# A change to a kernel

A Trainium2 kernel in raw Bass. Each change is traced through the code before it is run; then its result is given, and at the end why.

## The inputs

From the reference program:

~~~python
kernel_name = 'mk_xattn_seq_d4_seqx_r8_248a11'
~~~

The reference program's inputs, by name, type and shape:

~~~text
x: float32 [8, 128, 128]
ctx_2048: float32 [8, 128, 256]
mask_S_fk1: float32 [128]
mask_S_fk0: float32 [128]
L0_xattn_wq: float32 [128, 128]
L0_xattn_wk: float32 [256, 32]
L0_xattn_wv: float32 [256, 32]
L0_xattn_wo: float32 [128, 128]
L0_xattn_norm_w: float32 [128]
L1_xattn_Wq: float32 [128, 1024]
L1_xattn_Wk: float32 [256, 1024]
L1_xattn_Wv: float32 [256, 1024]
L1_xattn_Wo: float32 [1024, 128]
L1_xattn_bo: float32 [128]
L1_xattn_token_indices_A: int32 [2]
L1_xattn_token_indices_B: int32 [2]
L2_xattn_Wq: float32 [128, 1024]
L2_xattn_Wk: float32 [256, 1024]
L2_xattn_Wv: float32 [256, 1024]
L2_xattn_Wo: float32 [1024, 128]
L2_xattn_bo: float32 [128]
L2_xattn_token_indices_A: int32 [2]
L2_xattn_token_indices_B: int32 [2]
L3_xattn_wq: float32 [128, 128]
L3_xattn_wk: float32 [256, 32]
L3_xattn_wv: float32 [256, 32]
L3_xattn_wo: float32 [128, 128]
L3_xattn_norm_w: float32 [128]
~~~

## The kernel

This version passes the check below.

~~~python
from contextlib import ExitStack
import numpy as np
import concourse.bass as bass
from concourse import mybir
ALU = mybir.AluOpType
ACT = mybir.ActivationFunctionType
F32 = mybir.dt.float32
F32R = mybir.dt.float32r
I32 = mybir.dt.int32
P = 128
B, T, C = 8, 128, 128
S, CT = 128, 256
HEADS = 16
WIDE_D, NARROW_D = 64, 8
KV_HEADS = 4
REP = HEADS // KV_HEADS
INNER = HEADS * WIDE_D
SUPPRESS = 20.0
NARROW_SCALE = float(1.0 / np.sqrt(np.float32(NARROW_D)))
EPS = 1e-5
CC = CT // P
IC = INNER // P
BANK = 512
PAIRS = B // 2
PAIR = 2 * S
NARROW = (0, 3)
LAYER_MASKS = 2 * 2
HUGE = 3.0e38
KV_C = KV_HEADS * NARROW_D
NQ, NO = 0, 2 * C
NARROW_COLS = 4 * C
NK, NV = 0, 2 * CC * C
NARROW_KV = NV + 2 * CC * KV_C
PIECE = CC * BANK
WQ, WO = 0, INNER
QO_COLS = INNER + IC * C
ROWS = [(2 * turn + p, l) for turn in range(2) for l in range(4) for p in range(2)]
JOBS = [(l, 2 * p + b) for p, l in ROWS for b in range(2)]
NJOBS = len(JOBS)
NARROW_JOBS = [n for n, (l, b) in enumerate(JOBS) if l in NARROW]
WIDE_ROWS = [(p, l) for p, l in ROWS if l not in NARROW]
NARROW_ROWS = [(p, l) for p, l in ROWS if l in NARROW]
KV_RING = 3
KD_RING = 2
PROBS_RING = 3
FILLS = {
    -1: ["kn0.0"],
    0: ["vn0"], 1: ["k0.0", "kn1.0"], 2: ["k0.1", "k0.2"], 3: ["k0.3", "v0.0"], 4: ["vn1", "v0.1"],
    5: ["v0.2", "bias"], 6: ["v0.3", "k1.0"], 7: ["k1.1", "k1.2"],
    8: ["k1.3"], 9: ["v1.0"], 10: ["v1.1", "kn0.3"], 11: ["v1.2", "vn2"], 12: ["v1.3", "k2.0"], 13: ["k2.1"],
    14: ["k2.2"], 15: ["k2.3", "v2.0"], 16: ["v2.1", "k3.0"], 17: ["k3.1"], 18: ["v2.2", "k3.2"], 19: ["v2.3"],
    20: ["k3.3"], 21: ["v3.0"], 22: ["v3.1"], 23: ["v3.2", "kn1.3"],
    24: ["v3.3"], 25: ["k4.0", "kn2.0"], 26: ["k4.1", "vn3"], 27: ["k4.2"], 28: ["k4.3"], 29: ["v4.0", "kn3.0"],
    30: ["v4.1", "v4.2"], 31: ["v4.3"], 32: ["k5.0", "k5.1"], 33: ["k5.2"], 34: ["k5.3", "v5.0"], 35: ["v5.1"],
    36: ["v5.2", "v5.3"], 37: ["k6.0"], 38: ["k6.1", "k6.2"], 39: ["k6.3", "v6.0"],
    41: ["v6.1"], 43: ["kn2.3", "v6.2"], 44: ["v6.3"], 45: ["k7.0"], 46: ["k7.1"], 47: ["k7.2"], 48: ["k7.3"],
    50: ["v7.0"], 53: ["v7.1", "kn3.3"], 55: ["v7.2"], 57: ["v7.3"],
}
FILL_ORDER = [name for t in sorted(FILLS) for name in FILLS[t]]
KN_ORDER = [name for name in FILL_ORDER if name.startswith("kn")]
def fill_bank(name):
    return FILL_ORDER.index(name) % 2
def fill_count(name):
    return FILL_ORDER.index(name) // 2 + 1
def job(n):
    return JOBS[n] if 0 <= n < NJOBS else (None, None)
def is_narrow(n):
    return 0 <= n < NJOBS and JOBS[n][0] in NARROW
def is_wide(n):
    return 0 <= n < NJOBS and JOBS[n][0] not in NARROW
def uses(n, h):
    return sum(2 if is_wide(m) else 1 for m in range(n)) + (h + 1 if is_wide(n) else 1)
def narrow_index(n):
    return NARROW_JOBS.index(n)
def build(nc, xT, ctxT, narrow_w, narrow_kv, kv_w, qo_w, small, tokens, outT):
    with ExitStack() as ctx:
        def sb(name, shape, dt=F32):
            return ctx.enter_context(nc.sbuf_tensor(name, shape, dt))
        def sem(name):
            return ctx.enter_context(nc.semaphore(name))
        def pair(name):
            return [sem(f"{name}_{i}") for i in range(2)]
        def bank(name):
            return ctx.enter_context(nc.psum_tensor(name, [P, BANK], F32))
        scores_ps = [bank(f"scores_ps{i}") for i in range(2)]
        pt_ps = [bank(f"pt_ps{i}") for i in range(2)]
        fill_ps = [bank(f"fill_ps{i}") for i in range(2)]
        v_ps, q_ps = bank("v_ps"), bank("q_ps")
        y_ps, qn_ps, ms_ps = v_ps[:, 0:T], q_ps[:, 0:T], q_ps[:, T:T + 2]
        wn = sb("wn", [P, NARROW_COLS])
        wn_hi = sb("wn_hi", [P, NARROW_KV], F32R)
        wn_lo = sb("wn_lo", [P, NARROW_KV], F32R)
        w_qo = sb("w_qo", [P, 2, QO_COLS])
        w_hi = sb("w_hi", [P, 8, PIECE], F32R)
        w_lo = sb("w_lo", [P, 8, PIECE], F32R)
        smalls = sb("smalls", [P, P + REP + 4 + 2 + 1])
        identity = smalls[:, 0:P]
        rep_mask = smalls[:, P:P + REP]
        vec = smalls[:, P + REP:P + REP + 4]
        mask = smalls[:, P + REP + 4:P + REP + 6]
        key_index = smalls[:, P + REP + 6:]
        tok_i = sb("tok_i", [P, LAYER_MASKS, 2], I32)
        tok_f = sb("tok_f", [P, LAYER_MASKS, 4])
        suppress = sb("suppress", [P, 2])
        col_bias = sb("col_bias", [P, 2, S])
        no_bias = sb("no_bias", [P, 1])
        mean_w = sb("mean_w", [P, P])
        half_power = sb("half_power", [P, 1])
        x = sb("x", [P, B, T])
        x_sq = sb("x_sq", [P, 2, T])
        rms = sb("rms", [P, 2])
        inv_rms = sb("inv_rms", [P, 2])
        c_hi = sb("c_hi", [P, PAIRS, CC, PAIR], F32R)
        c_lo = sb("c_lo", [P, PAIRS, CC, PAIR], F32R)
        kT = sb("kT", [P, KV_RING, IC, PAIR])
        v = sb("v", [P, KV_RING, 2, INNER])
        kn_hi = sb("kn_hi", [P, 2, PAIR], F32R)
        kn_lo = sb("kn_lo", [P, 2, PAIR])
        kd_hi = sb("kd_hi", [P, KD_RING, REP, S], F32R)
        kd_lo = sb("kd_lo", [P, KD_RING, REP, S], F32R)
        vn = sb("vn", [P, B, 2, KV_C])
        v_narrow = sb("v_narrow", [P, 2, REP * (P + NARROW_D)])
        qT = sb("qT", [P, IC, T])
        qn_hi = sb("qn_hi", [P, 2, T], F32R)
        qn_lo = sb("qn_lo", [P, 2, T], F32R)
        oT = sb("oT", [P, IC, T])
        probs = sb("probs", [P, PROBS_RING, 2, BANK])
        probsT = sb("probsT", [P, 2, 2, BANK])
        negmax = sb("negmax", [P, 2, 2, 4])
        rowsum = sb("rowsum", [P, 2, 2, 4])
        inv = sb("inv", [P, 2, 2, 4])
        keys_space = [kT[:, i].rearrange("p c t -> p (c t)") for i in range(KV_RING)]
        values_space = [v[:, i].rearrange("p b i -> p (b i)") for i in range(KV_RING)]
        PIECE_SPACE = [keys_space[1], keys_space[1], keys_space[2], keys_space[2],
                       values_space[1], values_space[1], keys_space[2], keys_space[2]]
        piece_in = [PIECE_SPACE[i][:, i % 2 * PIECE:(i % 2 + 1) * PIECE] for i in range(8)]
        CONTEXT_SPACE = [values_space[0], values_space[0], values_space[2], values_space[2]]
        c_in = [CONTEXT_SPACE[p][:, p % 2 * CC * PAIR:(p % 2 + 1) * CC * PAIR].rearrange("p (c t) -> p c t", c=CC)
                for p in range(PAIRS)]
        wn_in = oT[:].rearrange("p c t -> p (c t)")[:, 0:NARROW_KV]
        scratch = qT[:].rearrange("p c t -> p (c t)")
        diagonals = scratch[:, 0:2 * 2 * S].rearrange("p (j s) -> p j s", j=4)
        hits = sb("hits", [P, 2, 2])
        only_a = sb("only_a", [P, 2])
        tokens_loaded, smalls_loaded, qo_loaded = sem("tokens_loaded"), sem("smalls_loaded"), pair("qo_loaded")
        narrow_q_loaded, narrow_o_loaded, narrow_kv_loaded = (
            sem("narrow_q_loaded"), sem("narrow_o_loaded"), sem("narrow_kv_loaded"))
        x_loaded = [sem(f"x_loaded_{p}") for p in range(2)]
        c_loaded = [sem(f"c_loaded_{p}") for p in range(PAIRS)]
        piece_loaded = [sem(f"piece_loaded_{i}") for i in range(8)]
        narrow_hi, narrow_lo, norms_folded = sem("narrow_hi"), sem("narrow_lo"), sem("norms_folded")
        piece_hi = sem("piece_hi")
        piece_lo = [sem("piece_lo_0"), sem("piece_lo_1"), sem("piece_lo_2")]
        c_rounded, c_split = sem("c_rounded"), sem("c_split")
        rest_rounded, rest_split = sem("rest_rounded"), sem("rest_split")
        ones_made, zeros_made, setup_step, diagonals_made, bias_made = (
            sem("ones_made"), sem("zeros_made"), sem("setup_step"), sem("diagonals_made"), sem("bias_made"))
        sq_ready, rms_out, rms_made = sem("sq_ready"), sem("rms_out"), sem("rms_made")
        fill_full, fill_read = pair("fill_full"), pair("fill_read")
        kn_rounded, kn_split, kd_made, vn_made = sem("kn_rounded"), sem("kn_split"), sem("kd_made"), sem("vn_made")
        q_full, q_read = sem("q_full"), sem("q_read")
        qn_hi_made, qn_lo_made = sem("qn_hi_made"), sem("qn_lo_made")
        scores_full, scores_read = pair("scores_full"), pair("scores_read")
        exps_made, inv_made, probs_made = pair("exps_made"), pair("inv_made"), pair("probs_made")
        pt_full, pt_read = pair("pt_full"), pair("pt_read")
        v_full, v_read = sem("v_full"), sem("v_read")
        y_full, y_read = sem("y_full"), sem("y_read")
        out_stored = sem("out_stored")
        HALVES = [(n, h) for n in range(NJOBS + 2) for h in range(2)]
        def valid(o):
            return 0 <= o < 2 * NJOBS
        def late_copy(o):
            return valid(o) and o >= 2 * NJOBS - 8
        block = ctx.enter_context(nc.Block())
        @block.sync
        def _(sp):
            def piece(i):
                sp.dma_start(piece_in[i], kv_w[:, i]).then_inc(piece_loaded[i], 16)
            def context(p):
                sp.dma_start(c_in[p], ctxT[:, :, p * PAIR:(p + 1) * PAIR]).then_inc(c_loaded[p], 16)
            context(0)
            sp.dma_start(x[:, 0:2], xT[:, 0:2 * T].rearrange("c (b t) -> c b t", b=2)).then_inc(x_loaded[0], 16)
            sp.dma_start(wn[:, NQ:NO], narrow_w[:, NQ:NO]).then_inc(narrow_q_loaded, 16)
            sp.dma_start(smalls[:], small).then_inc(smalls_loaded, 16)
            piece(0)
            piece(1)
            context(1)
            sp.dma_start(wn[:, NO:], narrow_w[:, NO:]).then_inc(narrow_o_loaded, 16)
            piece(2)
            piece(3)
            sp.dma_start(x[:, 2:], xT[:, 2 * T:].rearrange("c (b t) -> c b t", b=B - 2)).then_inc(x_loaded[1], 16)
            sp.dma_start(w_qo[:, 0], qo_w[:, 0]).then_inc(qo_loaded[0], 16)
            piece(4)
            piece(5)
            context(2)
            context(3)
            for i in range(6, 8):
                sp.wait_ge(piece_lo[0], 4)
                piece(i)
            sp.dma_start(w_qo[:, 1], qo_w[:, 1]).then_inc(qo_loaded[1], 16)
            for n in range(NJOBS):
                l, b = job(n)
                if l == 3:
                    sp.wait_ge(y_read, n + 1)
                    sp.dma_start(outT[:, b * T:(b + 1) * T], x[:, b, :]).then_inc(out_stored, 16)
            sp.wait_ge(out_stored, 16 * B)
        @block.gpsimd
        def _(pool):
            def split_context(p):
                if p > 1:
                    pool.wait_ge(c_loaded[p], 16)
                    nc.gpsimd.tensor_copy(c_hi[:, p], c_in[p]).then_inc(rest_rounded, 1)
                pool.wait_ge(rest_rounded, p)
                nc.gpsimd.tensor_tensor(c_lo[:, p], c_in[p], c_hi[:, p].bitcast(F32),
                                        ALU.subtract).then_inc(rest_split, 1)
            def diagonal_keys(n, part):
                l, b = job(n)
                name, i = f"kn{b // 2}.{l}", narrow_index(n)
                ring = KN_ORDER.index(name) % 2
                if part == 0:
                    pool.wait_ge(kn_rounded, KN_ORDER.index(name) + 1)
                    if i >= KD_RING:
                        pool.wait_ge(scores_full[1], 2 * NARROW_JOBS[i - KD_RING] + 2)
                else:
                    pool.wait_ge(kn_split, KN_ORDER.index(name) + 1)
                kn, kd = ((kn_hi, kd_hi), (kn_lo, kd_lo))[part]
                keys = kn[:, ring, b % 2 * S:(b % 2 + 1) * S]
                if part == 0:
                    keys = keys.bitcast(F32)
                nc.gpsimd.tensor_tensor(kd[:, i % KD_RING], keys.unsqueeze(1).broadcast_to([P, REP, S]),
                                        rep_mask.unsqueeze(2).broadcast_to([P, REP, S]), ALU.mult
                                        ).then_inc(kd_made, 1)
            def split_keys(name):
                i = KN_ORDER.index(name)
                pool.wait_ge(fill_read[fill_bank(name)], fill_count(name))
                nc.gpsimd.tensor_copy(kn_hi[:, i % 2], kn_lo[:, i % 2]).then_inc(kn_rounded, 1)
                pool.wait_ge(kn_rounded, i + 1)
                nc.gpsimd.tensor_tensor(kn_lo[:, i % 2], kn_lo[:, i % 2], kn_hi[:, i % 2].bitcast(F32), ALU.subtract
                                        ).then_inc(kn_split, 1)
            def narrow_values(n):
                l, b = job(n)
                i, name = narrow_index(n), f"vn{b // 2}"
                pool.wait_ge(fill_read[fill_bank(name)], fill_count(name))
                if i >= 2:
                    m = NARROW_JOBS[i - 2]
                    pool.wait_ge(v_full, uses(m, 1))
                place = v_narrow[:, i % 2].rearrange("p (r s) -> p r s", r=REP)[:, :, 0:P].rearrange(
                    "p r (g q d) -> p r g q d", g=KV_HEADS, q=REP)[:, :, :, 0, :]
                values = vn[:, b, NARROW.index(l)].rearrange("p (g d) -> p g d", g=KV_HEADS)
                nc.gpsimd.tensor_copy(place, values.unsqueeze(1).broadcast_to([P, REP, KV_HEADS, NARROW_D])
                                      ).then_inc(vn_made, 1)
            def inverse_root(n):
                pool.wait_ge(rms_out, narrow_index(n) + 1)
                nc.gpsimd.tensor_tensor(inv_rms[:, n % 2:n % 2 + 1], rms[:, n % 2:n % 2 + 1], half_power[:],
                                        ALU.pow).then_inc(rms_made, 1)
            def square(n):
                l, b = job(n)
                if l == 0:
                    pool.wait_ge(x_loaded[0 if b < 2 else 1], 16)
                else:
                    pool.wait_ge(y_read, JOBS.index((2, b)) + 1)
                if narrow_index(n) >= 2:
                    pool.wait_ge(q_full, uses(NARROW_JOBS[narrow_index(n) - 2], 0))
                nc.gpsimd.tensor_tensor(x_sq[:, n % 2, :], x[:, b, :], x[:, b, :], ALU.mult).then_inc(sq_ready, 1)
            def normalise(o, side):
                pool.wait_ge(inv_made[side], o + 1)
                p4 = probs[:, o % PROBS_RING, side, :].rearrange("p (h k) -> p h k", h=4)
                nc.gpsimd.tensor_tensor(
                    p4, p4, inv[:, o % 2, side, :].unsqueeze(2).broadcast_to([P, 4, S]), ALU.mult,
                ).then_inc(probs_made[side], 1)
            def split_piece(i):
                pool.wait_ge(piece_hi, i + 1)
                nc.gpsimd.tensor_tensor(w_lo[:, i], piece_in[i], w_hi[:, i].bitcast(F32),
                                        ALU.subtract).then_inc(piece_lo[1], 1)
            def keys_half(n):
                return {0: None, 1: None, 2: 1}.get(n, 2 * n - 4)
            def half(o):
                if valid(o):
                    normalise(o, 0)
                    normalise(o, 1)
                for n in NARROW_JOBS:
                    if o == 2 * n - 2 and n > 0:
                        inverse_root(n)
                    if o == 2 * n - 4 and n >= 2:
                        square(n)
                    if o == keys_half(n):
                        if job(n)[1] % 2 == 0:
                            split_keys(f"kn{job(n)[1] // 2}.{job(n)[0]}")
                        diagonal_keys(n, 0)
                    if o == 2 * n - 3 and n >= 2:
                        diagonal_keys(n, 1)
                    if o == 2 * n:
                        narrow_values(n)
                if o in (3, 4):
                    split_piece(o + 1)
                if o == 9:
                    split_context(2)
                if o == 10:
                    split_context(3)
            nc.gpsimd.memset(half_power[:], -0.5)
            nc.gpsimd.memset(mean_w[:], 1.0 / C).then_inc(ones_made, 1)
            nc.gpsimd.memset(v_narrow[:], 0.0).then_inc(zeros_made, 1)
            pool.wait_ge(zeros_made, 1)
            square(0)
            pool.wait_ge(smalls_loaded, 16)
            diagonal_keys(0, 0)
            inverse_root(0)
            diagonal_keys(0, 1)
            square(1)
            diagonal_keys(1, 0)
            diagonal_keys(1, 1)
            split_context(1)
            for n, h in HALVES:
                half(2 * n + h)
        @block.scalar
        def _(act):
            def round_piece(i):
                act.wait_ge(piece_loaded[i], 16)
                nc.scalar.activation(w_hi[:, i], piece_in[i], ACT.Copy).then_inc(piece_hi, 1)
            def fill_out(name):
                bank, count = fill_bank(name), fill_count(name)
                source = fill_ps[bank]
                act.wait_ge(fill_full[bank], count)
                if name.startswith("kn"):
                    i = KN_ORDER.index(name)
                    if i == 0:
                        nc.scalar.activation(kn_hi[:, 0], source[:, 0:PAIR], ACT.Copy).then_inc(kn_rounded, 1)
                        return
                    if i >= 2:
                        before = KN_ORDER[i - 2]
                        last = max(n for n, (l, b) in enumerate(JOBS) if f"kn{b // 2}.{l}" == before)
                        act.wait_ge(kd_made, 2 * narrow_index(last) + 2)
                    nc.scalar.activation(kn_lo[:, i % 2], source[:, 0:PAIR], ACT.Copy).then_inc(fill_read[bank], 1)
                    return
                if name.startswith("vn"):
                    p = int(name[2])
                    nc.scalar.activation(vn[:, 2 * p:2 * p + 2].rearrange("p b l c -> p (b l c)"),
                                         source[:, 0:2 * 2 * KV_C], ACT.Copy).then_inc(fill_read[bank], 1)
                    return
                f, m = int(name[1]), int(name[3])
                if m == 0 and f == 0 and name[0] == "v":
                    act.wait_ge(rest_split, 1)
                if m == 0 and f == 1:
                    act.wait_ge(*((piece_lo[0], 2) if name[0] == "k" else (piece_lo[1], 2)))
                if m == 0 and f == 2:
                    act.wait_ge(*((piece_lo[2], 2) if name[0] == "k" else (rest_split, 3)))
                if name[0] == "k":
                    dst = kT[:, f % KV_RING, 2 * m:2 * m + 2, :].rearrange("p c t -> p (c t)")
                else:
                    dst = v[:, f % KV_RING, m // 2, m % 2 * BANK:(m % 2 + 1) * BANK]
                nc.scalar.activation(dst, source[:], ACT.Copy).then_inc(fill_read[bank], 1)
            def wide_queries(n, h):
                if n == 4:
                    act.wait_ge(bias_made, 1)
                act.wait_ge(q_full, uses(n, h))
                nc.scalar.activation(qT[:, 4 * h:4 * h + 4, :], q_ps[:].rearrange("p (c t) -> p c t", c=4),
                                     ACT.Copy, scale=-WIDE_D ** -0.5).then_inc(q_read, 1)
            def exponentials(o, side):
                act.wait_ge(scores_read[side], o + 1)
                for q in range(4):
                    e = probs[:, o % PROBS_RING, side, q * S:(q + 1) * S]
                    last = nc.scalar.activation(e, e, ACT.Exp, scale=-1.0, bias=negmax[:, o % 2, side, q:q + 1],
                                                accum_out=rowsum[:, o % 2, side, q:q + 1])
                last.then_inc(exps_made[side], 1)
            def half(n, h):
                o = 2 * n + h
                if h == 0 and is_wide(n):
                    wide_queries(n, 1)
                if h == 1 and is_wide(n + 1):
                    wide_queries(n + 1, 0)
                for name in FILLS.get(o - 1, [])[1:]:
                    if name != "bias":
                        fill_out(name)
                if valid(o):
                    exponentials(o, 0)
                if late_copy(o - 2):
                    act.wait_ge(pt_full[1], o - 1)
                    nc.scalar.activation(probsT[:, o % 2, 1, :], pt_ps[1][:], ACT.Copy).then_inc(pt_read[1], 1)
                if valid(o):
                    exponentials(o, 1)
                for name in FILLS.get(o, [])[:1]:
                    fill_out(name)
                if o in (0, 1):
                    round_piece(o + 2)
                if 3 <= o <= 6:
                    round_piece(o + 1)
            act.dma_start(wn_in, narrow_kv).then_inc(narrow_kv_loaded, 16)
            act.dma_start(tok_i[:].rearrange("p l t -> p (l t)"), tokens.broadcast_to([P, 2 * LAYER_MASKS])
                          ).then_inc(tokens_loaded, 16)
            act.wait_ge(c_loaded[0], 16)
            nc.scalar.activation(c_hi[:, 0], c_in[0], ACT.Copy).then_inc(c_rounded, 1)
            fill_out("kn0.0")
            act.wait_ge(narrow_kv_loaded, 16)
            nc.scalar.activation(wn_hi[:], wn_in, ACT.Copy).then_inc(narrow_hi, 1)
            round_piece(0)
            round_piece(1)
            act.wait_ge(c_loaded[1], 16)
            nc.scalar.activation(c_hi[:, 1], c_in[1], ACT.Copy).then_inc(rest_rounded, 1)
            for n, h in HALVES:
                half(n, h)
        @block.vector
        def _(dve):
            steps = [0]
            def setup(ins):
                steps[0] += 1
                ins.then_inc(setup_step, 1)
                dve.wait_ge(setup_step, steps[0])
            def norm_weights():
                for n in range(2):
                    wq = wn[:, NQ + n * C:NQ + (n + 1) * C]
                    nc.vector.tensor_scalar(wq, wq, vec[:, n:n + 1], None, ALU.mult).then_inc(norms_folded, 1)
            def match_tokens():
                dve.wait_ge(tokens_loaded, 16)
                setup(nc.vector.tensor_copy(tok_f[:, :, 0:2], tok_i[:]))
                setup(nc.vector.tensor_scalar(tok_f[:, :, 2:4], tok_f[:, :, 0:2], float(S), None, ALU.add))
                setup(nc.vector.tensor_scalar(tok_f[:], tok_f[:], key_index, None, ALU.is_equal))
                setup(nc.vector.tensor_reduce(hits[:].rearrange("p l m -> p (l m)"), tok_f[:], mybir.AxisListType.X, ALU.max))
                setup(nc.vector.tensor_scalar(only_a[:], hits[:, :, 1], -1.0, 1.0, ALU.mult, ALU.add))
                setup(nc.vector.tensor_tensor(only_a[:], only_a[:], hits[:, :, 0], ALU.mult))
                for j in range(4):
                    on = hits[:, j, 1:2] if j < 2 else only_a[:, j - 2:j - 1]
                    nc.vector.tensor_scalar(diagonals[:, j, :], identity, on, None, ALU.mult).then_inc(diagonals_made, 1)
            def column_bias():
                bank = fill_bank("bias")
                setup(nc.vector.tensor_scalar(suppress[:], mask, -SUPPRESS * C, SUPPRESS * C, ALU.mult, ALU.add))
                dve.wait_ge(fill_full[bank], fill_count("bias"))
                columns = fill_ps[bank][:].rearrange("p (j s) -> p j s", j=4)
                setup(nc.vector.tensor_scalar(col_bias[:], columns[:, 0:2], suppress[:, 1:2], None, ALU.mult))
                setup(nc.vector.scalar_tensor_tensor(
                    out=col_bias[:], in0=columns[:, 2:4], scalar=suppress[:, 0:1], in1=col_bias[:],
                    op0=ALU.mult, op1=ALU.add))
                dve.sem_inc(fill_read[bank], 1)
                dve.sem_inc(bias_made, 1)
            def split_piece(i):
                dve.wait_ge(piece_hi, i + 1)
                nc.vector.tensor_tensor(w_lo[:, i], piece_in[i], w_hi[:, i].bitcast(F32),
                                        ALU.subtract).then_inc(piece_lo[0 if i < 4 else 2], 1)
            def first_keys_rest():
                dve.wait_ge(kn_rounded, 1)
                nc.vector.tensor_tensor(kn_lo[:, 0], fill_ps[fill_bank("kn0.0")][:, 0:PAIR], kn_hi[:, 0].bitcast(F32),
                                        ALU.subtract).then_inc(kn_split, 1)
                dve.wait_ge(kn_split, 1)
                dve.sem_inc(fill_read[fill_bank("kn0.0")], 1)
            def narrow_queries(n):
                use = narrow_index(n) + 1
                dve.wait_ge(q_full, uses(n, 0))
                nc.vector.tensor_scalar(rms[:, n % 2:n % 2 + 1], ms_ps[:, 0:1], EPS, None, ALU.add
                                        ).then_inc(rms_out, 1)
                nc.vector.tensor_scalar(qn_hi[:, n % 2], qn_ps, -NARROW_SCALE, None, ALU.mult).then_inc(qn_hi_made, 1)
                dve.wait_ge(qn_hi_made, use)
                nc.vector.scalar_tensor_tensor(
                    out=qn_lo[:, n % 2], in0=qn_ps, scalar=-NARROW_SCALE, in1=qn_hi[:, n % 2].bitcast(F32),
                    op0=ALU.mult, op1=ALU.subtract).then_inc(qn_lo_made, 1)
                dve.wait_ge(qn_lo_made, use)
                dve.sem_inc(q_read, 1)
            def scores_out(o, side):
                n, h = o // 2, o % 2
                l, b = job(n)
                bias = no_bias[:].broadcast_to([P, S]) if l in NARROW else col_bias[:, l - 1, :]
                scale = inv_rms[:, n % 2:n % 2 + 1] if l in NARROW else 1.0
                if l in NARROW and h == 0 and side == 0:
                    dve.wait_ge(rms_made, narrow_index(n) + 1)
                dve.wait_ge(scores_full[side], o + 1)
                for q in range(4):
                    cols = slice(q * S, (q + 1) * S)
                    last = nc.vector.tensor_tensor_reduce(
                        out=probs[:, o % PROBS_RING, side, cols], in0=scores_ps[side][:, cols], in1=bias, scale=scale,
                        scalar=HUGE, op0=ALU.add, op1=ALU.min, accum_out=negmax[:, o % 2, side, q:q + 1])
                last.then_inc(scores_read[side], 1)
            def inverse_sums(o, side):
                dve.wait_ge(exps_made[side], o + 1)
                nc.vector.reciprocal(inv[:, o % 2, side, :], rowsum[:, o % 2, side, :]).then_inc(inv_made[side], 1)
            def transposes_out(o, side):
                dve.wait_ge(pt_full[side], o + 1)
                nc.vector.tensor_copy(probsT[:, o % 2, side, :], pt_ps[side][:]).then_inc(pt_read[side], 1)
            def outputs_out(n, h):
                dve.wait_ge(v_full, uses(n, h))
                if is_narrow(n):
                    nc.vector.tensor_copy(oT[:, 0, :], v_ps[:, 0:T]).then_inc(v_read, 1)
                else:
                    nc.vector.tensor_copy(oT[:, 4 * h:4 * h + 4, :], v_ps[:].rearrange("p (c q) -> p c q", c=4)
                                          ).then_inc(v_read, 1)
            def add_input(n):
                l, b = job(n)
                dve.wait_ge(y_full, n + 1)
                if l in NARROW:
                    ins = nc.vector.tensor_tensor(x[:, b, :], y_ps, x[:, b, :], ALU.add)
                else:
                    ins = nc.vector.scalar_tensor_tensor(out=x[:, b, :], in0=y_ps, scalar=vec[:, l + 1:l + 2],
                                                         in1=x[:, b, :], op0=ALU.add, op1=ALU.add)
                ins.then_inc(y_read, 1)
            def half(n, h):
                o = 2 * n + h
                if h == 1 and n >= 2:
                    add_input(n - 2)
                if valid(o):
                    scores_out(o, 0)
                if valid(o - 1):
                    inverse_sums(o - 1, 1)
                if valid(o):
                    scores_out(o, 1)
                if valid(o - 3) and (h == 0 or is_wide(n - 1)):
                    outputs_out((o - 3) // 2, (o - 3) % 2)
                if h == 1 and is_narrow(n + 1):
                    narrow_queries(n + 1)
                if valid(o - 2):
                    transposes_out(o - 2, 0)
                    if not late_copy(o - 2):
                        transposes_out(o - 2, 1)
                if o == 0:
                    split_piece(0)
                if valid(o):
                    inverse_sums(o, 0)
                if o in (0, 1, 2):
                    split_piece(o + 1)
                if o == 3:
                    match_tokens()
                if o == 5:
                    column_bias()
                if o in (6, 7):
                    split_piece(o)
            nc.vector.memset(no_bias[:], 0.0)
            dve.wait_ge(smalls_loaded, 16)
            dve.wait_ge(narrow_q_loaded, 16)
            norm_weights()
            first_keys_rest()
            narrow_queries(0)
            dve.wait_ge(c_rounded, 1)
            nc.vector.tensor_tensor(c_lo[:, 0], c_in[0], c_hi[:, 0].bitcast(F32), ALU.subtract).then_inc(c_split, 1)
            dve.wait_ge(narrow_hi, 1)
            nc.vector.tensor_tensor(wn_lo[:], wn_in, wn_hi[:].bitcast(F32), ALU.subtract).then_inc(narrow_lo, 1)
            for n, h in HALVES:
                half(n, h)
        @block.tensor
        def _(pe):
            def three(out, stationary, moving):
                for n, ((a_hi, a_lo), (b_hi, b_lo)) in enumerate(zip(stationary, moving)):
                    nc.tensor.matmul(out, a_hi, b_hi, start=(n == 0), stop=False)
                    nc.tensor.matmul(out, a_lo, b_hi, start=False, stop=False)
                    last = nc.tensor.matmul(out, a_hi, b_lo, start=False, stop=(n == len(moving) - 1))
                return last
            def narrow_parts(first, cols):
                return wn_hi[:, first:first + cols], wn_lo[:, first:first + cols]
            def piece_parts(i, first, cols):
                return w_hi[:, i, first:first + cols], w_lo[:, i, first:first + cols]
            def context_split(p):
                if p == 0:
                    pe.wait_ge(c_split, 1)
                else:
                    pe.wait_ge(rest_split, p)
            def piece_split(i):
                if i < 4:
                    pe.wait_ge(piece_lo[0], i + 1)
                else:
                    pe.wait_ge(piece_lo[i // 2 - 1], i % 2 + 1)
            def project_context(name):
                bank, count = fill_bank(name), fill_count(name)
                out = fill_ps[bank]
                if count > 1:
                    pe.wait_ge(fill_read[bank], count - 1)
                if name == "kn0.0":
                    pe.wait_ge(narrow_kv_loaded, 16)
                    pe.wait_ge(c_loaded[0], 16)
                    for c in range(CC):
                        last = nc.tensor.matmul(out[:, 0:PAIR], wn_in[:, NK + c * C:NK + (c + 1) * C], c_in[0][:, c, :],
                                                start=(c == 0), stop=(c == CC - 1))
                elif name == "bias":
                    pe.wait_ge(diagonals_made, 4)
                    last = nc.tensor.matmul(out[:], mean_w[:], diagonals.rearrange("p j s -> p (j s)"), start=True, stop=True)
                elif name.startswith("kn"):
                    p, n = int(name[2]), NARROW.index(int(name[4]))
                    context_split(p)
                    pe.wait_ge(narrow_lo, 1)
                    last = three(out[:, 0:PAIR], [narrow_parts(NK + (n * CC + c) * C, C) for c in range(CC)],
                                 [(c_hi[:, p, c, :], c_lo[:, p, c, :]) for c in range(CC)])
                elif name.startswith("vn"):
                    p = int(name[2])
                    context_split(p)
                    pe.wait_ge(narrow_lo, 1)
                    for b in range(2):
                        keys = slice(b * S, (b + 1) * S)
                        last = three(out[:, b * 2 * KV_C:(b + 1) * 2 * KV_C],
                                     [(c_hi[:, p, c, keys], c_lo[:, p, c, keys]) for c in range(CC)],
                                     [narrow_parts(NV + c * 2 * KV_C, 2 * KV_C) for c in range(CC)])
                else:
                    f, m = int(name[1]), int(name[3])
                    p, l = WIDE_ROWS[f]
                    context_split(p)
                    first = 4 * (l - 1)
                    if name[0] == "k":
                        piece_split(first + m // 2)
                        for n in range(2):
                            chunk = 2 * m + n
                            last = three(out[:, n * PAIR:(n + 1) * PAIR],
                                         [piece_parts(first + chunk // 4, c * BANK + chunk % 4 * P, P)
                                          for c in range(CC)],
                                         [(c_hi[:, p, c, :], c_lo[:, p, c, :]) for c in range(CC)])
                    else:
                        b, n = m // 2, m % 2
                        piece_split(first + 2 + n)
                        keys = slice(b * S, (b + 1) * S)
                        last = three(out[:], [(c_hi[:, p, c, keys], c_lo[:, p, c, keys]) for c in range(CC)],
                                     [piece_parts(first + 2 + n, c * BANK, BANK) for c in range(CC)])
                last.then_inc(fill_full[bank], 1)
            def queries(n, h):
                l, b = job(n)
                if l in NARROW and h == 1:
                    return
                if n > 0:
                    pe.wait_ge(q_read, uses(n, h) - 1)
                if l in NARROW:
                    pe.wait_ge(sq_ready, narrow_index(n) + 1)
                    first = NQ + NARROW.index(l) * C
                    nc.tensor.matmul(qn_ps, wn[:, first:first + C], x[:, b, :], start=True, stop=True)
                    nc.tensor.matmul(ms_ps, x_sq[:, n % 2, :], mean_w[:, 0:2], start=True, stop=True
                                     ).then_inc(q_full, 1)
                    return
                pe.wait_ge(qo_loaded[l - 1], 16)
                pe.wait_ge(y_read, JOBS.index((l - 1, b)) + 1)
                for c in range(4):
                    first = WQ + (4 * h + c) * P
                    last = nc.tensor.matmul(q_ps[:, c * T:(c + 1) * T], w_qo[:, l - 1, first:first + P], x[:, b, :],
                                            start=True, stop=True)
                last.then_inc(q_full, 1)
            def scores(n, h):
                o = 2 * n + h
                l, b = job(n)
                if o > 0:
                    pe.wait_ge(scores_read[0], o)
                    pe.wait_ge(scores_read[1], o)
                if l in NARROW:
                    i = narrow_index(n)
                    pe.wait_ge(kd_made, 2 * i + 2)
                    pe.wait_ge(qn_lo_made, i + 1)
                    keys_hi, keys_lo = (kd[:, i % KD_RING].rearrange("p r k -> p (r k)") for kd in (kd_hi, kd_lo))
                    for m, (queries_part, keys_part) in enumerate(
                            ((qn_hi, keys_hi), (qn_lo, keys_hi), (qn_hi, keys_lo))):
                        for side in range(2):
                            rows = slice(32 * (2 * h + side), 32 * (2 * h + side) + 32)
                            last = nc.tensor.matmul(scores_ps[side][:], queries_part[rows, n % 2, :],
                                                    keys_part[rows, :], start=(m == 0), stop=(m == 2))
                            if m == 2:
                                last.then_inc(scores_full[side], 1)
                    return
                pe.wait_ge(q_read, uses(n, h))
                f = WIDE_ROWS.index((b // 2, l))
                for m in (2 * h, 2 * h + 1):
                    pe.wait_ge(fill_read[fill_bank(f"k{f}.{m}")], fill_count(f"k{f}.{m}"))
                for c in range(4):
                    for side in range(2):
                        rows = slice(side * WIDE_D, (side + 1) * WIDE_D)
                        last = nc.tensor.matmul(scores_ps[side][:, c * S:(c + 1) * S], qT[rows, 4 * h + c, :],
                                                kT[rows, f % KV_RING, 4 * h + c, b % 2 * S:(b % 2 + 1) * S],
                                                start=True, stop=True)
                        if c == 3:
                            last.then_inc(scores_full[side], 1)
            def transpose_probs(o):
                for side in range(2):
                    pe.wait_ge(probs_made[side], o + 1)
                    if o > 0:
                        pe.wait_ge(pt_read[side], o)
                    for q in range(4):
                        cols = slice(q * S, (q + 1) * S)
                        last = nc.tensor.transpose(pt_ps[side][:, cols], probs[:, o % PROBS_RING, side, cols], identity)
                    last.then_inc(pt_full[side], 1)
            def weighted_values(n, h):
                o = 2 * n + h
                l, b = job(n)
                if l in NARROW and h == 0:
                    return
                if n > 0:
                    pe.wait_ge(v_read, uses(n, h) - 1)
                if n > 0 and (h == 0 or l in NARROW):
                    pe.wait_ge(y_read, n)
                for side in range(2):
                    pe.wait_ge(pt_read[side], o + 1)
                if l in NARROW:
                    i = narrow_index(n)
                    pe.wait_ge(vn_made, i + 1)
                    for r in range(REP):
                        for g in range(KV_HEADS):
                            rows = slice(32 * g, 32 * g + 32)
                            first = r * P + rows.start
                            last = nc.tensor.matmul(v_ps[rows, 0:T], v_narrow[:, i % 2, first:first + 32],
                                                    probsT[:, g // 2, g % 2, r * T:(r + 1) * T], start=(r == 0),
                                                    stop=(r == REP - 1))
                    last.then_inc(v_full, 1)
                    return
                f = WIDE_ROWS.index((b // 2, l))
                name = f"v{f}.{2 * (b % 2) + h}"
                pe.wait_ge(fill_read[fill_bank(name)], fill_count(name))
                for c in range(4):
                    for side in range(2):
                        head = 8 * h + 2 * c + side
                        last = nc.tensor.matmul(
                            v_ps[side * WIDE_D:(side + 1) * WIDE_D, c * T:(c + 1) * T],
                            v[:, f % KV_RING, b % 2, head * WIDE_D:(head + 1) * WIDE_D],
                            probsT[:, h, side, c * T:(c + 1) * T], start=True, stop=True)
                last.then_inc(v_full, 1)
            def output_projection(n):
                l, b = job(n)
                pe.wait_ge(v_read, uses(n, 1))
                if n == 0:
                    pe.wait_ge(narrow_o_loaded, 16)
                for c in range(1 if l in NARROW else IC):
                    if l in NARROW:
                        first = NO + NARROW.index(l) * C
                        w = wn[:, first:first + C]
                    else:
                        first = WO + c * C
                        w = w_qo[:, l - 1, first:first + C]
                    last = nc.tensor.matmul(y_ps, w, oT[:, c, :], start=(c == 0),
                                            stop=(c == (1 if l in NARROW else IC) - 1))
                last.then_inc(y_full, 1)
            def half(n, h):
                o = 2 * n + h
                if valid(o):
                    scores(n, h)
                if valid(o - 3):
                    weighted_values((o - 3) // 2, (o - 3) % 2)
                if valid(o - 2):
                    transpose_probs(o - 2)
                for name in FILLS.get(o, []):
                    project_context(name)
                if n + 1 < NJOBS:
                    queries(n + 1, h)
                if h == 0 and n >= 2:
                    output_projection(n - 2)
            def warm_up(count):
                for _ in range(count):
                    nc.tensor.matmul(v_ps[:, 0:T], mean_w[:], mean_w[:], start=True, stop=True)
            pe.wait_ge(ones_made, 1)
            warm_up(9)
            project_context("kn0.0")
            warm_up(2)
            pe.wait_ge(norms_folded, 2)
            queries(0, 0)
            warm_up(6)
            for n, h in HALVES:
                half(n, h)
def kernel(**inputs):
    from concourse import bacc
    from concourse.bass_utils import run_bass_kernel_spmd
    a = {k: np.ascontiguousarray(x) for k, x in inputs.items()}
    def chunks(w):
        return w.reshape(-1, P, w.shape[1]).transpose(1, 0, 2).reshape(P, -1)
    def narrow_keys(w):
        w = np.repeat(w.reshape(CT, KV_HEADS, 1, NARROW_D), REP, axis=2)
        return chunks(w.reshape(CT, P))
    def pieces(w):
        return w.reshape(CC, P, 2, BANK).transpose(1, 2, 0, 3).reshape(P, 2, PIECE)
    narrow_w = np.concatenate([a[f"L{l}_xattn_wq"] for l in NARROW] + [a[f"L{l}_xattn_wo"] for l in NARROW], axis=1)
    narrow_kv = np.concatenate(
        [narrow_keys(a[f"L{l}_xattn_wk"]) for l in NARROW]
        + [chunks(np.concatenate([a[f"L{l}_xattn_wv"] for l in NARROW], axis=1))], axis=1)
    kv_w = np.concatenate([pieces(a[f"L{l}_xattn_{w}"]) for l in (1, 2) for w in ("Wk", "Wv")], axis=1)
    qo_w = np.stack([np.concatenate([chunks(a[f"L{l}_xattn_{w}"]) for w in ("Wq", "Wo")], axis=1) for l in (1, 2)],
                    axis=1)
    vectors = [a[name] for name in ("L0_xattn_norm_w", "L3_xattn_norm_w", "L1_xattn_bo", "L2_xattn_bo",
                                    "mask_S_fk1", "mask_S_fk0")]
    tokens = np.concatenate([a[f"L{l}_xattn_token_indices_{m}"] for l in (1, 2) for m in "AB"])[None, :]
    if tokens.dtype.itemsize == 8:
        tokens = tokens.view(np.int32)[:, ::2]
    row = np.arange(P)
    constants = np.concatenate([np.eye(P), row[:, None] // NARROW_D % REP == np.arange(REP)], axis=1)
    arrays = {
        "xT": a["x"].reshape(B * T, C).T,
        "ctxT": a["ctx_2048"].reshape(B * S, CC, P).transpose(2, 1, 0),
        "narrow_w": narrow_w, "narrow_kv": narrow_kv, "kv_w": kv_w, "qo_w": qo_w,
        "small": np.concatenate([constants.astype(np.float32), np.stack(vectors, axis=1),
                                 row[:, None].astype(np.float32)], axis=1),
        "tokens": tokens,
    }
    nc = bacc.Bacc("TRN2", target_bir_lowering=False, num_devices=1)
    arrays = {f"in_{k}": np.ascontiguousarray(x) for k, x in arrays.items()}
    args = [nc.dram_tensor(k, x.shape, mybir.dt.from_np(x.dtype), kind="ExternalInput").ap()
            for k, x in arrays.items()]
    args.append(nc.dram_tensor("outT", (C, B * T), F32, kind="ExternalOutput").ap())
    build(nc, *args)
    r = run_bass_kernel_spmd(nc, [arrays], core_ids=[0])
    return np.ascontiguousarray(r.results[0]["outT"].T).reshape(B, T, C)
~~~

## The check

Each version is built for the chip and then run in the instruction-level simulator with its race detector on. The run must end, and the outputs must be finite and agree with the reference within bounds. A version can fail by a data race, a semaphore race, a deadlock, NaN or inf, wrong values, a read of memory that it has not written, or a refusal by the build. The simulator fills memory that was never written with NaN and refuses most reads of bytes that still belong to an earlier tile.

## Change 1, to the kernel above

~~~diff
--- before.py
+++ after.py
@@ -169,8 +169,8 @@
         HALVES = [(n, h) for n in range(NJOBS + 2) for h in range(2)]
         def valid(o):
             return 0 <= o < 2 * NJOBS
-        def late_copy(o):
-            return valid(o) and o >= 2 * NJOBS - 8
+        def scalar_copy(o):
+            return valid(o) and is_narrow(o // 2)
         block = ctx.enter_context(nc.Block())
         @block.sync
         def _(sp):
@@ -373,11 +373,11 @@
                         fill_out(name)
                 if valid(o):
                     exponentials(o, 0)
-                if late_copy(o - 2):
+                if valid(o):
+                    exponentials(o, 1)
+                if scalar_copy(o - 2):
                     act.wait_ge(pt_full[1], o - 1)
                     nc.scalar.activation(probsT[:, o % 2, 1, :], pt_ps[1][:], ACT.Copy).then_inc(pt_read[1], 1)
-                if valid(o):
-                    exponentials(o, 1)
                 for name in FILLS.get(o, [])[:1]:
                     fill_out(name)
                 if o in (0, 1):
@@ -505,7 +505,7 @@
                     narrow_queries(n + 1)
                 if valid(o - 2):
                     transposes_out(o - 2, 0)
-                    if not late_copy(o - 2):
+                    if not scalar_copy(o - 2):
                         transposes_out(o - 2, 1)
                 if o == 0:
                     split_piece(0)
~~~

### Trace

1. Hunk by hunk.
 - Predicate: `late_copy` (o >= 56) becomes `scalar_copy`, true when `is_narrow(o // 2)`.
 - Scalar queue: `exponentials(o, 1)` now precedes the copy of half o-2 from `pt_ps[1]` to `probsT[:, o % 2, 1]`; the copy waits `pt_full[1]` and increments `pt_read[1]`.
 - Vector queue: skips side 1 under the new predicate. No space, shape or bank is added.

2. Coverage. `ROWS` gives jobs 0-3 layer 0, 4-7 layer 1, 8-11 layer 2, 12-15 layer 3, repeating at 16. Narrow halves are o = 0-7, 24-39 and 56-63; the rest are wide. Scalar and Vector evaluate the same predicate on o-2, so each half is copied exactly once. `HALVES` reaches o = 65, so copies 62 and 63 are issued. All three printed uses of the old name are replaced.

3. Legality. The operands are those of the old late copy: fp32 PSUM into SBUF on ScalarE, which can read PSUM. `o % 2` equals `(o-2) % 2`, and `o - 1` is copy o-2's count plus one. This closes.

4. Can the now alternating increments of `pt_read[1]` satisfy a wait out of turn? Copy k waits `pt_full[1]` >= k+1. PE issues transposes k only after `pe.wait_ge(pt_read[side], o)` with o = k. At k = 8 Vector follows Scalar's increment 8; at k = 24 Scalar follows Vector's increment 24. Copies never overlap. `weighted_values` waits k+1 when PE has issued transposes only through k, so the count cannot pass k+1. Each wait has one possible set of increments.

5. Can a scalar write to `probsT` overtake a reader? Narrow `weighted_values(n, 1)` reads both slots. Take job 0: it runs in PE half 4, ahead of `transpose_probs(2)` in the same half. Scalar copy 2 waits `pt_full[1]` >= 3. The Trainium skill (TensorE) states that MATMULs start and complete in program order, so that count means the job 0 reads are over. At k = 8, the Vector write after narrow job 3, `weighted_values(7)` likewise precedes transposes 8 in PE half 10. At k = 24 the previous slot reader is wide half 22, in PE half 25, earlier still. No race.

6. Does Vector lose an ordering it got from side-1 `pt_full` waits? `scores_out(o, 1)` overwrites `probs[:, o % 3, 1]`, last read by transposes o-3. It waits `scores_full[1]` >= o+1. PE issues those scores in half o, after transposes o-3 in half o-1. In-order completion on PE orders the overwrite.

7. Is there a PSUM collision on `pt_ps[1]`? PE rewrites it only after `pt_read[1]`, and a copy reads it only after `pt_full[1]`. Side 0 on Vector is a separate bank. Closed.

8. Does the move create a cycle? First trip: Scalar half 2 runs both exponentials, then waits `pt_full[1]` >= 1. PE half 2 issues transposes 0 before `FILLS[2]`, needing Pool's `normalise(0, 1)` and Vector's `inverse_sums(0, 1)` in half 1. That needs only `exponentials(0, 1)`.
 PE half 4 waits `pt_read[1]` >= 2 from Scalar half 3, whose exponentials need Vector's scores 3 and whose copy needs PE half 3. Its k0.3 fill comes after transposes 1, and v0.0 waits the read of k0.2 made at the start of Scalar half 3.

9. Setup work behind the copies: `round_piece(4)` ends Scalar half 3, and Pool's half-3 split waits for it; `normalise(1)` was earlier on Pool, so copy 1 does not depend on that split. `bias` in PE half 5 needs v0.1, read at the start of Scalar half 5; `column_bias` then raises `bias_made`, needed only in Scalar half 7. No cycle.

10. Middle trip, o = 26. Scalar reads kn2.0 first, waiting `kd_made` >= 12 from Pool half 23. Copy 24 needs Pool's `normalise(24)`, which precedes `square(14)` in Pool half 24. `square(14)` waits Vector's `add_input(10)` in half 25, fed by PE half 24. Pool half 26's `diagonal_keys(15, 0)` waits scores 27; PE half 26's transposes 24 wait for `normalise(24)` and copy 23, made by Vector in half 25.

11. Last trips: halves 64 and 65 have no exponentials; copies 62 and 63 wait only for PE's transposes there, and PE half 66 does not exist. `weighted_values(63)` would be half 66, yet `HALVES` stops at 65, so the range must be recounted in step 12.

12. Correction: `n in range(NJOBS + 2)` reaches n = 33, so halves run to 67. PE half 66 does `weighted_values(63)` and `output_projection(31)`; Vector half 67 does `add_input(31)`. The tail drains.

13. Nothing found fails. The riskiest access is Scalar's write of `probsT` side 1 without Vector's `v_full` wait; `act.wait_ge(pt_full[1], o - 1)` closes it through PE order, and the `pt_read` handshake orders the alternating engines. The forecast is a pass.

Verdict before the run: it passes the check (chance of passing: 92 in 100).

### Result

The version failed with a data race.

~~~text
RaceCondition: Single-core race (core 0)
WRITE(inv) without proper synchronization with prior op READ(inv) which is Pool instruction #232, but this WRITE is only synchronized with Pool instructions through #231.
Prior Instruction I-585 :  PL TensorTensor wait:S[inv_made_1]>=62 out=[dt.float32@probs_set+1536:[[3072, 128], [1, 512]]] in=[dt.float32@probs_set+1536:[[3072, 128], [1, 512]], dt.float32@inv_set+12:[[16, 128], [1, 4], [0, 128]]] op=AluOpType.mult  update:S[probs_made_1]++1
Current Instruction I-2972 : DVE Reciprocal wait:S[exps_made_1]>=64 out=[dt.float32@inv_set+12:[[16, 128], [1, 4]]] in=[dt.float32@rowsum_set+12:[[16, 128], [1, 4]]]  update:S[inv_made_1]++1
~~~

## Trying a fix

The message names Vector's `inverse_sums(63, 1)` (`exps_made_1` >= 64) overwriting the slot of `inv` that Pool's `normalise(61, 1)` (`inv_made_1` >= 62, #232) reads. Before the change, Scalar waited `pt_full[1]` >= 62 before `exponentials(63, 1)`, so `exps_made[1]` carried the end of that read. The move of `exponentials(o, 1)` above the copy breaks this. Vector half 63 no longer copies side 1, and its side-0 wait proves only `normalise(61, 0)`, #231. For earlier o, `scores_out(o + 1, 0)` covers the slot: PE issues those scores after transposes o-2. Half 64 has no scores. With two slots of `inv`, a repair must order the write after `normalise(o - 2, side)`. Waiting on `probs_made[side]` in `inverse_sums` names that reader directly and keeps the moved exponentials and the new split of copies.

~~~diff
--- before.py
+++ after.py
@@ -469,4 +469,6 @@
                 last.then_inc(scores_read[side], 1)
             def inverse_sums(o, side):
+                if o >= 2:
+                    dve.wait_ge(probs_made[side], o - 1)
                 dve.wait_ge(exps_made[side], o + 1)
                 nc.vector.reciprocal(inv[:, o % 2, side, :], rowsum[:, o % 2, side, :]).then_inc(inv_made[side], 1)
~~~

`normalise(o - 2, side)` raises `probs_made[side]` to o-1, so the reciprocal follows the read of its slot. Later increments come behind the counted ones on Pool. Apart from (63, 1), each wait repeats an order already held through scores or the side-0 copy. There, `normalise(61, 1)` needs only `inverse_sums(61, 1)` from Vector half 62, so no cycle appears. The remaining risk is a hidden fault in the last copies, whose handshakes look complete. Chance of passing: 93 in 100.

The patched version passed the check.

The run confirms that the added waits order the last reciprocal after its reader; the patched version was not run on a chip. Only the wait in `inverse_sums(63, 1)` adds an order, so only that write's overlap with `normalise(61, 1)` goes, and the change stays whole. "Vector half 63 no longer copies side 1" is false: `late_copy(61)` already held, so it did not copy side 1 before either. The code shows no other place to mend.

## Why change 1 failed

The code's rule: `inv[:, o % 2, side, :]` has two slots, so a reciprocal must follow Pool's read made two halves earlier. What protected the last one was the PE count that Scalar waited for before its last side-1 exponentials.

A chip has no order here either, since the Trainium skill's architecture overview says that engines synchronise only through semaphores. A late Pool could scale side 1 of half 61 by half 63's reciprocals (not run).

The trace in hindsight. Step 6 asked only what Vector loses by skipping side 1, and only about `probs`. At the tail Vector loses nothing: `late_copy` and `scalar_copy` both hold for o = 56 to 63. Step 8 tested the move of `exponentials(o, 1)` for a cycle only, never for what `exps_made[1]` had been proving to its waiter.

No step visited `inv`. Step 11 noted that "halves 64 and 65 have no exponentials" but did not run Vector half 64, where `if valid(o - 1): inverse_sums(o - 1, 1)` comes with no `scores_out` before it. Applying step 6's own PE argument to `inv` at o = 63 would have shown that scores 64 do not exist.

The end of `HALVES` at 65 in steps 2 and 11 was also false, and so was step 11's claim that PE half 66 does not exist; step 12 corrected the end to 67. Step 13 called `probsT` the riskiest access, which was not the buffer at risk, and its forecast of a pass was false.

To carry over. When an instruction moves ahead of a semaphore wait on its queue, list every reused buffer whose safety rested on that instruction's own increment implying the wait. Recheck the last trips, where a later loop body's waits no longer supply the order.
